# A change to a kernel

A Trainium2 kernel in raw Bass. Each change is traced through the code before it is run; then its result is given, and at the end why.

## The inputs

From the reference program:

~~~python
kernel_name = 'mk_gnn_resnorm_d4_gnn_r8_7e25ef'
~~~

The reference program's inputs, by name, type and shape:

~~~text
x: float32 [6250, 64]
src: int32 [206250]
dst: int32 [206250]
edge_attr_32: float32 [206250, 32]
edge_weight: float32 [206250]
edge_weight_n2: float32 [206250]
L0_gnn_W_low: float32 [64, 64]
L0_gnn_W_high: float32 [64, 64]
L0_gnn_W_mlp: float32 [64, 64]
L0_gnn_av_low: float32 [64, 1]
L0_gnn_av_high: float32 [64, 1]
L0_gnn_av_mlp: float32 [64, 1]
L0_gnn_att_vec: float32 [3, 3]
L1_gnn_u: float32 [16, 1]
L1_gnn_W1: float32 [97, 128]
L1_gnn_b1: float32 [128]
L1_gnn_W2: float32 [128, 64]
L1_gnn_b2: float32 [64]
L2_gnn_g: float32 [64, 256]
L2_gnn_mu: float32 [4, 2]
L2_gnn_sigma: float32 [4, 2]
L2_gnn_root: float32 [64, 64]
L2_gnn_bias: float32 [64]
L3_gnn_W1: float32 [64, 160]
L3_gnn_b1: float32 [64]
L3_gnn_W2: float32 [64, 64]
L3_gnn_b2: float32 [64]
L3_gnn_w_ih: float32 [192, 64]
L3_gnn_w_hh: float32 [192, 64]
L3_gnn_b_ih: float32 [192]
L3_gnn_b_hh: float32 [192]
~~~

## The kernel

This version passes the check below. Parts that the changes do not touch are left out, as marked.

~~~python
import concourse.bass as bass
from concourse import mybir
from contextlib import ExitStack
P = 128
CB = 32
BE = P * CB
SC = 10
SR = P * SC
NR = 4
SUB = 7
D = 64
F = 32
RW = F + 4
AT_DST, AT_LOW, AT_HIGH, AT_SRC = F, F + 1, F + 2, F + 3
HID = 128
W = 128
WS = 160
# ... lines 18 to 36 left out
    z.NT, z.NP, z.NB = tiles, tiles * P, tiles // TB
# ... lines 38 to 48 left out
def wait(eng, sem, value):
    if isinstance(value, int) and value <= 0:
        return
    eng.wait_ge(sem, value)
# ... lines 53 to 64 left out
    def sb(name, shape, dt=fp32):
        return ctx.enter_context(nc.sbuf_tensor(name, shape, dt))
    def ps(name, shape, dt=fp32):
        return ctx.enter_context(nc.psum_tensor(name, shape, dt))
    def sem(name):
        return nc.alloc_semaphore(name)
    return sb, ps, sem
def setup(nc, z, k, a):
    NBK = z.NBK
    with ExitStack() as ctx:
        sb, ps, sem = make(nc, ctx)
# ... lines 76 to 104 left out
        with nc.Block() as block:
# ... lines 106 to 125 left out
            def _(pool):
                pool.iota(iota_i[:, :], pattern=[[1, P]], base=0, channel_multiplier=0).then_inc(iotas, 1)
                pool.iota(iota_pi[:, :], pattern=[[0, 1]], base=0, channel_multiplier=1).then_inc(iotas, 1)
                pool.iota(n_at[:, :], pattern=[[1, NR * NBK]], base=0, channel_multiplier=0).then_inc(iotas, 1)
                pool.iota(steps_i[:, :], pattern=[[1, WS]], base=0, channel_multiplier=0).then_inc(iotas, 1)
# ... lines 131 to 140 left out
            def _(dve):
                v = nc.vector
                v.memset(k.acc0[:, :], 0.0)
                v.memset(k.most[:, :], -BIG)
                v.memset(k.total[:, :], 0.0)
                v.memset(k.cnt_grid[:, :], 0.0)
                dve.wait_ge(iotas, 4)
                v.tensor_copy(k.iota[:, :], iota_i[:, :])
# ... lines 149 to 174 left out
                v.tensor_scalar(steps[:, :], k.iota[0:1, 0:MW], float(WS), None, ALU.mult)
                v.tensor_scalar(k.shift[:, :], k.iota[0:1, 0:MW], float(WS), None, ALU.mult)
# ... lines 177 to 184 left out
                v.tensor_scalar(k.near[:, :], srcf[:, :], float(W), None, ALU.is_lt)
# ... lines 186 to 188 left out
                v.tensor_tensor(k.near[:, :], k.near[:, :], dstf[:, :], ALU.mult)
                v.tensor_reduce(windows[:, :], steps[:, :], AX, ALU.add)
                v.tensor_scalar(k.cell_at[:, :], k.iota[:, 0:NBK], float(z.cells), None, ALU.mult)
                v.tensor_scalar(k.sec_at[:, :], k.iota[:, 0:NBK], float(NR * SR), float(z.grid_rows), ALU.mult, ALU.add)
# ... lines 193 to 196 left out
def placing(nc, z, k, a):
    NT, NBK, HC = z.NT, z.NBK, CB // 2
    BK = 8
    with ExitStack() as ctx:
        sb, ps, sem = make(nc, ctx)
# ... lines 202 to 205 left out
        hot_lo = sb("hot_lo", [P, CB, P], bf16)
        hot_hi = sb("hot_hi", [P, CB, NT], bf16)
        upto = sb("upto", [P, CB, NT], bf16)
        last_b = sb("last_b", [P, 3, NT], bf16)
        last_f = sb("last_f", [P, 4, NT])
        ident_b = sb("ident_b", [P, P], bf16)
        prod = sb("prod", [P, HC, NT])
        rank = sb("rank", [P, CB])
        prim = sb("prim", [P, CB])
        sec = sb("sec", [P, CB])
        sums = sb("sums", [P, 2 * CB + NT])
        incl = sb("incl", [P, CB])
        pos = sb("pos", [P, CB])
        away = sb("away", [P, CB])
        grid = [sb(f"grid{j}", [P, NT, RW]) for j in range(3)]
# ... lines 221 to 227 stand in the diff
        ones16 = sb("ones16", [P, 1], bf16)
# ... lines 229 to 239 stand in the diff
        lo_in = sem("lo_in")
        grid_in = [sem(f"grid_in{j}") for j in range(3)]
        drel_out = [sem(f"drel_out{j}") for j in range(3)]
        (hot_ready, lo_hot_ready, upto_ready, found_ready, found_read, sec_ready, tot_ready, place_ready,
         val_ready, hot16_ready, sub_done, grid_used, drel_ready, deg_ready, ones16_set, batch_ready, last_ready, last_held, starts, deg_out) = (
            sem(n) for n in ("hot_ready", "lo_hot_ready", "upto_ready", "found_ready", "found_read",
                             "sec_ready", "tot_ready", "place_ready", "val_ready", "hot16_ready", "sub_done", "grid_used",
                             "drel_ready", "deg_ready", "ones16_set", "batch_ready", "last_ready", "last_held", "placing_starts", "deg_out"))
        NS = NT // SUB
        gv = a["pay_d"][0:z.grid_rows, :].rearrange("(b l s) w -> b l (s w)", l=P, s=NT)
        sv = a["pay_d"][z.grid_rows:z.grid_rows + z.sec_rows, :].rearrange("(b p r) w -> b p (r w)", p=P, r=NR * SC)
        fg = a["fill"][0:z.cells, :].rearrange("(l s) w -> l (s w)", l=P)
        fs = a["fill"][0:NR * SR, :].rearrange("(p r) w -> p (r w)", p=P)
        def two_back(body, b, i, j):
            if isinstance(b, int) and b < 2:
                return
            body(b - 2, i - (j < 2), (j + 1) % 3)
        with nc.Block() as block:
            @block.sync
            def _(sp):
                def load_grid(b, i, j):
                    sp.wait_ge(rows_out[j], i * (CB * 16) + CB * 16)
                    sp.sem_inc(starts, 1)
                    sp.wait_ge(grid_used, b + 1)
                    sp.sem_inc(starts, 1)
                    sp.dma_start(grid[j][:, :, :].rearrange("p s w -> p (s w)"),
                                 gv[at(b)].rearrange("b l w -> (b l) w")).then_inc(grid_in[j], 16)
                def stage(b, i, j):
                    wait(sp, lo_hot_ready, b)
                    sp.sem_inc(starts, 1)
                    sp.dma_start(lo_row[:, :], a["lo_d"][at(b), :].to_broadcast([P, BE])).then_inc(lo_in, 16)
                    wait(sp, rows_out[j], i * (CB * 16))
# ... lines 272 to 280 left out
                sp.wait_ge(starts, 4 * NBK)
            @block.gpsimd
            def _(pool):
                def stage(b, i, j):
                    pool.wait_ge(filled[j], i * 32 + 32)
                    pool.wait_ge(row_in[j], i * 16 + 16)
                    pool.wait_ge(place_ready, b + 1)
                    pool.sem_inc(k.pool_steps, 1)
                    for c in range(CB):
                        pool.indirect_dma_start(a["pay_d"][:, :], bass.IndirectOffsetOnAxis(ap=place[j][:, c:c + 1], axis=0),
                                                row[j][:, c, :], None).then_inc(rows_out[j], 16)
                over_thirds(pool, NBK, stage)
            @block.scalar
            def _(act):
                sc = nc.scalar
# ... lines 296 to 306 stand in the diff
                    if t < 3:
                        sc.activation(last_b[:, t, :], end, ACT.Copy).then_inc(last_ready, 1)
                    sc.activation(last_f[:, t, :], end, ACT.Copy).then_inc(last_held, 1)
                def keep_upto(b, h):
                    act.wait_ge(batch_ready, b * 4 + (2 * h + 2))
                    wait(act, found_ready, b * 2)
                    sc.activation(upto[:, h * HC:(h + 1) * HC, :].rearrange("p (q c) s -> p q (c s)", q=2),
                                  pair[h][:, :, 0:BK * NT], ACT.Copy).then_inc(upto_ready, 1)
                def stage(b, i, j):
                    last(b, 0)
                    last(b, 1)
                    keep_upto(b, 0)
                    last(b, 2)
                    last(b, 3)
                    keep_upto(b, 1)
# ... lines 322 to 333 left out
            def _(pe):
                mm = nc.tensor.matmul
                pe.wait_ge(ones16_set, 2)
                def counts(b):
                    pe.wait_ge(hot_ready, b * 2 + 2)
                    for h in range(2):
                        wait(pe, found_read, (b - 1) * 2 + (h + 1))
                        for q in range(2):
                            t = 2 * h + q
                            if t:
                                pe.wait_ge(last_ready, b * 3 + t)
                                mm(pair[h][:, q, 0:BK * NT].rearrange("p (n s) -> p n s", s=NT), ident_b[:, :],
                                   last_b[:, t - 1, :].unsqueeze(1).to_broadcast([P, BK, NT]), start=True, stop=False)
                            for c in range(BK):
                                e = h * HC + q * BK + c
                                last = mm(pair[h][:, q, c * NT:BK * NT].rearrange("p (n s) -> p n s", s=NT), hot_lo[:, e, :],
                                          hot_hi[:, e, :].unsqueeze(1).to_broadcast([P, BK - c, NT]),
                                          start=(t == 0 and c == 0), stop=(c == BK - 1))
                            last.then_inc(batch_ready, 1)
                def lookups(b, h):
                    pe.wait_ge(lo_hot_ready, b + 1)
                    pe.wait_ge(upto_ready, b * 2 + (h + 1))
                    for q in range(2):
                        for c in range(BK):
                            e = h * HC + q * BK + c
                            last = mm(pair[h][:, q, c * NT:(c + 1) * NT], lo_hot[:, e * P:(e + 1) * P], upto[:, e, :],
                                      start=True, stop=True)
                    last.then_inc(found_ready, 1)
                def totals(b):
                    pe.wait_ge(sec_ready, b + 1)
                    mm(tot[:, 0:CB], k.after[:, :], sec[:, :], start=True, stop=True)
                    mm(tot[:, CB:2 * CB], k.ones[:, :], sec[:, :], start=True, stop=True).then_inc(tot_ready, 1)
                def spread(b, u):
                    if u == 0:
                        wait(pe, deg_ready, b)
                    pe.wait_ge(val_ready, b * NS + (u + 1))
                    for s in range(SUB):
                        mm(win[:, :], val[u % 2][:, s, :], onehot[u % 2][:, s, :], start=(u == 0 and s == 0),
                           stop=(u == NS - 1 and s == SUB - 1))
                    pe.wait_ge(hot16_ready, b * NS + (u + 1))
                    mm(deg[:, :], ones16[:, :], hot16[u % 2][:, 0:512], start=(u == 0), stop=False)
                    mm(deg[:, 0:SUB * W - 512], ones16[:, :], hot16[u % 2][:, 512:SUB * W], start=False,
# ... lines 376 to 389 left out
            def _(dve):
# ... lines 391 to 394 left out
                v.tensor_copy(iota, k.iota[:, :])
                dve.drain()
                dve.sem_inc(grid_used, 3)
# ... lines 398 to 400 left out
                def hots(b):
                    v.tensor_tensor(hot_lo[:, :, :], iota.unsqueeze(1).to_broadcast([P, CB, P]),
                                    k.lo[:, at(b, CB)].unsqueeze(2).to_broadcast([P, CB, P]),
                                    ALU.is_equal).then_inc(hot_ready, 1)
                    v.tensor_tensor(hot_hi[:, :, :], iota[:, 0:NT].unsqueeze(1).to_broadcast([P, CB, NT]),
# ... lines 406 to 409 left out
                def ranks(b):
                    for h in range(2):
                        part = slice(h * HC, (h + 1) * HC)
                        dve.wait_ge(found_ready, b * 2 + (h + 1))
                        v.tensor_tensor(prod[:, :, :].rearrange("p (q c) s -> p q (c s)", q=2), pair[h][:, :, 0:BK * NT],
                                        hot_hi[:, part, :].rearrange("p (q c) s -> p q (c s)", q=2),
                                        ALU.mult).then_inc(found_read, 1)
                        dve.drain()
                        v.tensor_reduce(rank[:, part], prod[:, :, :], AX, ALU.add)
                        dve.drain()
                    v.scalar_tensor_tensor(out=prim[:, :], in0=rank[:, :], scalar=1.0, in1=k.near[:, at(b, CB)],
# ... lines 421 to 423 left out
                def places(b, i, j):
                    dve.wait_ge(tot_ready, b + 1)
                    v.tensor_copy(sums[:, 0:2 * CB], tot[:, :])
# ... lines 427 to 445 left out
                    wait(dve, rows_out[j], i * (CB * 16))
                    v.tensor_tensor(place[j][:, :], away[:, :], pos[:, :], ALU.add).then_inc(place_ready, 1)
                def open_grid(b, i, j):
                    dve.wait_ge(grid_in[j], i * 16 + 16)
                    v.tensor_copy(dst_f[:, :], grid[j][:, :, AT_DST].bitcast(i32))
# ... lines 451 to 453 left out
                    v.tensor_scalar(held[:, :], dst_f[:, :], float(z.n), None, ALU.is_lt)
                    v.tensor_copy(weight, grid[j][:, :, AT_LOW:AT_HIGH + 1])
                    dve.drain()
                    v.tensor_scalar(pen, held[:, :], -1.0, BIG, ALU.add, ALU.mult)
                    v.tensor_tensor(k.cnt_grid[:, :], k.cnt_grid[:, :], held[:, :], ALU.add)
                def messages(b, i, j, u):
                    s = slice(u * SUB, (u + 1) * SUB)
                    wait(dve, sub_done, b * NS + (u - 1))
                    v.tensor_tensor(onehot[u % 2][:, :, :], iota.unsqueeze(1).to_broadcast([P, SUB, W]),
                                    drel[j][:, s].unsqueeze(2).to_broadcast([P, SUB, W]), ALU.is_equal)
                    x = k.x[:, u * SUB * D:(u + 1) * SUB * D].rearrange("p (t d) -> p t d", d=D)
                    v.tensor_tensor(val[u % 2][:, :, 0:D], x, weight[:, s, 0:1].to_broadcast([P, SUB, D]),
                                    ALU.mult)
                    v.tensor_tensor(val[u % 2][:, :, D:2 * D], x,
                                    weight[:, s, 1:2].to_broadcast([P, SUB, D]), ALU.mult)
# ... lines 469 to 479 stand in the diff
                    v.tensor_reduce(deg_w[:, :], deg[:, :].rearrange("a (g w) -> a w g", g=4), AX, ALU.add)
                    dve.drain().then_inc(deg_ready, 1)
                    v.tensor_tensor(k_deg[:, bass.ds(col, W)], deg_w[:, :], k_deg[:, bass.ds(col, W)], ALU.add)
                def stage(b, i, j):
                    hots(b)
                    two_back(open_grid, b, i, j)
                    for u in range(NS):
                        if u == 3:
                            ranks(b)
                        if u == 5:
                            places(b, i, j)
                        two_back(lambda b, i, j: messages(b, i, j, u), b, i, j)
                    two_back(close_grid, b, i, j)
                over_thirds(dve, NBK, stage)
# ... lines 494 to 543 left out
def layer0_rest(nc, z, k, a):
    NBK = z.NBK
    with ExitStack() as ctx:
        sb, ps, sem = make(nc, ctx)
# ... lines 548 to 558 left out
        win = [ps(f"r0_win{j}", [P, 512])[:, 0:WS] for j in range(3)]
        deg_ps = [ps(f"r0_deg_ps{j}", [P, 512])[0:1, 0:3 * WS] for j in range(3)]
        deg_t = ps("r0_deg_t", [P, 512])[:, 0:z.NT]
        near = ps("r0_near_dve", [P, 512])
        steps = near[:, 0:WS]
        weight = [near[:, WS + j * 2 * SC:WS + (j + 1) * 2 * SC].rearrange("p (c q) -> p c q", q=2) for j in range(3)]
# ... lines 565 to 568 left out
        onehot_ready, hot16_ready, win_ready = ([sem(f"r0_{what}_ready{j}") for j in range(3)] for what in ("onehot", "hot16", "win"))
# ... lines 570 to 574 left out
        with nc.Block() as block:
# ... lines 576 to 604 left out
            def _(act):
                count = n_windows(act, k)
                def body(n, m, b, j, r):
                    before = windows_before(act, z, k, m)
                    with act.Fori(0, count) as w:
                        act.wait_ge(onehot_ready[j], before + m + w + 1)
                        nc.scalar.activation(hot16[j][:, :], onehot[j][:, :, :].rearrange("p c w -> p (c w)"),
                                             ACT.Copy).then_inc(hot16_ready[j], 1)
                over_rounds(act, z, k, body)
            @block.tensor
            def _(pe):
# ... lines 616 to 618 left out
                def body(n, m, b, j, r):
                    before = windows_before(pe, z, k, m)
                    with pe.Fori(0, count) as w:
                        pe.wait_ge(val_ready, n + 1)
                        pe.wait_ge(onehot_ready[j], before + m + w + 1)
                        for c in range(SC):
                            mm(win[j][:, :], val[j][:, c, :], onehot[j][:, c, :], start=(c == 0), stop=(c == SC - 1))
# ... lines 626 to 637 left out
            def _(dve):
# ... lines 639 to 649 left out
                def prepare(n, m, b, j):
                    dve.wait_ge(row_in[j], m * 16 + 16)
                    v.tensor_copy(dst_f[:, :], row[j][:, :, AT_DST].bitcast(i32))
                    v.tensor_copy(weight[j], row[j][:, :, AT_LOW:AT_HIGH + 1])
# ... lines 654 to 657 left out
                    v.tensor_tensor(val[j][:, :, 0:D], xs[j][:, :, :], weight[j][:, :, 0:1].to_broadcast([P, SC, D]),
                                    ALU.mult)
                    v.tensor_tensor(val[j][:, :, D:2 * D], xs[j][:, :, :],
                                    weight[j][:, :, 1:2].to_broadcast([P, SC, D]), ALU.mult)
# ... lines 662 to 664 left out
                def finish(n, m, b, j):
                    before = windows_before(dve, z, k, m)
                    with dve.Fori(0, count) as w:
# ... lines 668 to 670 left out
                        v.tensor_tensor(k.acc0[:, bass.ds(col, WS)], win[j][:, :], k.acc0[:, bass.ds(col, WS)], ALU.add)
# ... lines 672 to 680 left out
def norm_vector(nc, dve, k, y, s, b, eps_in, eps_out, done):
    v = nc.vector
    flat = k.x[:, bass.ds(b * (TB * D), TB * D)].rearrange("p (t d) -> p t d", d=D)
# ... lines 684 to 700 left out
    v.tensor_tensor(flat, y[:, :, :], mean.unsqueeze(2).to_broadcast([P, TB, D]), ALU.mult).then_inc(done, 1)
# ... lines 702 to 705 left out
def layer0_nodes(nc, z, k, a):
    with ExitStack() as ctx:
        sb, ps, sem = make(nc, ctx)
# ... lines 709 to 731 left out
        with nc.Block() as block:
            @block.sync
            def _(sp):
# ... lines 735 to 737 left out
                for n, w in enumerate((a["L0_gnn_av_low"], a["L0_gnn_av_high"], a["L0_gnn_av_mlp"])):
# ... lines 739 to 755 left out
            def _(act):
                sc = nc.scalar
                def stage(b):
                    sc.activation(agg[:, :], k.acc0[:, at(b, TB * P)], ACT.Copy).then_inc(staged, 1)
# ... lines 760 to 773 left out
            def _(pe):
                pe.wait_ge(consts_in, 16 * 7)
                with pe.Fori(0, z.NB) as b:
                    pe.wait_ge(staged, b + 1)
                    pe.wait_ge(xt_in, b * 16 + 16)
                    for t in range(TB):
                        col = slice(t * P, (t + 1) * P)
                        o = slice(t * D, (t + 1) * D)
# ... lines 782 to 831 left out
        sb, ps, sem = make(nc, ctx)
# ... lines 833 to 841 left out
def layer1_places(nc, z, k, a):
    NT = z.NT
    with ExitStack() as ctx:
        sb, ps, sem = make(nc, ctx)
# ... lines 846 to 852 left out
        total = ps("total_t", [P, 512])[:, 0:NT]
        sums, iotas = sem("place_sums"), sem("place_iotas")
        with nc.Block() as block:
            @block.tensor
            def _(pe):
                nc.tensor.matmul(below[:, :], k.after[:, :], k.cnt_sec[:, :], start=True, stop=True).then_inc(sums, 1)
                nc.tensor.matmul(total[:, :], k.ones[:, :], k.cnt_sec[:, :], start=True, stop=True).then_inc(sums, 1)
            @block.gpsimd
            def _(pool):
                pool.iota(steps_i[:, :], pattern=[[4096, z.pairs]], base=3 * 2048, channel_multiplier=0).then_inc(iotas, 1)
                pool.iota(trash_i[:, :], pattern=[[P, 3 * SC]], base=z.SR4, channel_multiplier=1).then_inc(iotas, 1)
            @block.vector
            def _(dve):
# ... lines 866 to 868 left out
                v.tensor_tensor_scan(incl[:, 1:NT + 1], k.ones[:, 0:NT], total[:, :], 0.0, ALU.mult, ALU.add)
# ... lines 870 to 894 left out
def layer1_scatter(nc, z, k, a):
    NT = z.NT
    with ExitStack() as ctx:
        sb, ps, sem = make(nc, ctx)
        row = [sb(f"s_row{j}", [P, SC, RW]) for j in range(3)]
        place = [sb(f"s_place{j}", [P, SC], i32) for j in range(3)]
        nothing = sb("s_nothing", [P, 4 * RW])
# ... lines 902 to 929 left out
        with nc.Block() as block:
# ... lines 931 to 973 left out
            def _(act):
                sc = nc.scalar
                def spread(n, j):
                    act.wait_ge(keys_ready, n + 1)
                    sc.activation(keys[:, :, :], key[j][:, :].unsqueeze(2).to_broadcast([P, SC, P]), ACT.Copy).then_inc(bc_in, 1)
                def copies(n):
                    act.wait_ge(turned_ready, n + 1)
                    sc.activation(lo_hot[:, 0:8 * P], turned[:, 0, :], ACT.Copy).then_inc(lo_hot_ready, 1)
                    sc.activation(lo_hot[:, 8 * P:SC * P], turned[:, 1, 0:2 * P], ACT.Copy).then_inc(lo_hot_ready, 1)
# ... lines 983 to 1019 left out
            def _(dve):
# ... lines 1021 to 1068 left out
                v.tensor_copy(numbers, k.iota[:, :])
# ... lines 1070 to 1080 left out
def layer1_scan(nc, z, k, a):
    TU = 4
    S = TU * P
    with ExitStack() as ctx:
        sb, ps, sem = make(nc, ctx)
# ... lines 1086 to 1101 left out
        with nc.Block() as block:
            @block.sync
            def _(sp):
                pairs = scan_pairs(sp, z, k)
                def step(j, b):
                    wait(sp, laid, j - 1)
                    wait(sp, key_laid, j - 1)
# ... lines 1109 to 1113 left out
            def _(pool):
# ... lines 1115 to 1121 left out
                def step(j, b):
                    pool.wait_ge(ld_in[b], (j - b) * 32 + 64)
                    wait(pool, turned, j - 1)
# ... lines 1125 to 1136 left out
            def _(pe):
                def turn_back(j, b):
                    pe.wait_ge(scanned, j * 2 + 2)
                    wait(pe, st_ready, j * 2)
                    for s, scan in enumerate((sums[b], maxs[b])):
# ... lines 1142 to 1144 left out
                def step(j, b):
                    pe.wait_ge(laid, j + 1)
                    pe.wait_ge(key_laid, j + 1)
                    wait(pe, keys_ready, j)
                    wait(pe, scanned, (j - 1) * 2)
# ... lines 1150 to 1159 left out
            def _(act):
                sc = nc.scalar
                def copy_out(j, b):
# ... lines 1163 to 1165 left out
                    for s in range(2):
                        sc.activation(st[b][:, :, :, s * F:(s + 1) * F].rearrange("p q i f -> p i q f"),
                                      back[:, s, :].rearrange("p (i q f) -> p i q f", q=4, f=F), ACT.Copy).then_inc(st_ready, 1)
                def scan_inputs(j, b):
                    act.wait_ge(turned, j + 1)
                    wait(act, same_ready, j)
                    if isinstance(j, int) and j == 0:
                        sc.activation(keys[0][:, 0:1], k.ones[:, 0:1], ACT.Copy, scale=-1.0)
                    else:
                        sc.activation(keys[b][:, 0:1], keys[1 - b][:, S:S + 1], ACT.Copy)
                    sc.activation(keys[b][:, 1:S + 1], key_t[:, :], ACT.Copy).then_inc(keys_ready, 1)
                    act.wait_ge(same_ready, j + 1)
                    wait(act, scanned, (j - 1) * 2)
                    sc.activation(cut[b][:, :], same[b][:, :], ACT.Copy, bias=-BIG, scale=BIG).then_inc(cut_ready, 1)
                    if not (isinstance(j, int) and j < 1):
                        copy_out(j - 1, 1 - b)
                def step(j, b):
                    act.wait_ge(ld_in[b], (j - b) * 32 + 64)
                    rows = ld[b][:, :, :].rearrange("p q (i w) -> p i q w", w=RW)
                    sc.activation(key_w[b][:, :, :, :], rows[:, :, :, AT_SRC:AT_SRC + 1].bitcast(i32).to_broadcast([P, TU, 4, F]),
                                  ACT.Copy).then_inc(key_laid, 1)
# ... lines 1187 to 1193 left out
            def _(dve):
                v = nc.vector
                def step(j, b):
# ... lines 1197 to 1199 left out
                    wait(dve, back_ready, j - 1)
# ... lines 1201 to 1208 left out
def layer1_nodes(nc, z, k, a):
    Z = 3 * F + 2
    with ExitStack() as ctx:
        sb, ps, sem = make(nc, ctx)
# ... lines 1213 to 1226 left out
        tmp = sb("l1_tmp", [P, TB, 2 * F])
# ... lines 1228 to 1237 left out
        with nc.Block() as block:
# ... lines 1239 to 1255 left out
            def _(dve):
# ... lines 1257 to 1275 left out
                def features(b):
                    total = k.total[:, at(b, TB * F)].rearrange("p (t f) -> p t f", f=F)
                    most = k.most[:, at(b, TB * F)].rearrange("p (t f) -> p t f", f=F)
                    v.tensor_copy(zb[:, :, 0:F], total)
                    v.tensor_copy(zb[:, :, F:2 * F], most)
                    for q in range(4):
                        part = ends[:, at(b, TB), :] if q == 3 else edge[:, q, :].unsqueeze(1).to_broadcast([P, TB, 2 * F])
                        dve.drain()
                        v.tensor_tensor(tmp[:, :, 0:F], in_q[:, at(b, TB), q:q + 1].to_broadcast([P, TB, F]), part[:, :, 0:F],
                                        ALU.mult)
                        v.tensor_tensor(tmp[:, :, F:2 * F], pen_q[:, at(b, TB), q:q + 1].to_broadcast([P, TB, F]),
                                        part[:, :, F:2 * F], ALU.add)
                        dve.drain()
                        v.tensor_tensor(zb[:, :, 0:F], zb[:, :, 0:F], tmp[:, :, 0:F], ALU.add)
                        v.tensor_tensor(zb[:, :, F:2 * F], zb[:, :, F:2 * F], tmp[:, :, F:2 * F], ALU.max)
# ... lines 1291 to 1311 left out
            def _(pe):
                pe.wait_ge(consts_in, 16 * 5)
                with pe.Fori(0, z.NB) as b:
# ... lines 1315 to 1319 left out
                    for h, (t0, t1_) in enumerate(halves):
# ... lines 1321 to 1327 left out
            def _(act):
                sc = nc.scalar
                with act.Fori(0, z.NB) as b:
                    act.wait_ge(zt_ready, b + 1)
                    for h, (t0, t1_) in enumerate(halves):
                        sc.activation(zt[:, t0 * P:t1_ * P], zt_ps[:, h, 0:(t1_ - t0) * P], ACT.Copy).then_inc(zt_copied, 1)
                    act.wait_ge(ht_ready, b + 1)
                    for h, (t0, t1_) in enumerate(halves):
# ... lines 1336 to 1341 left out
        sb, ps, sem = make(nc, ctx)
# ... lines 1343 to 1351 left out
def layer2_tables(nc, z, k, a):
    with ExitStack() as ctx:
        sb, ps, sem = make(nc, ctx)
# ... lines 1355 to 1366 left out
        with nc.Block() as block:
# ... lines 1368 to 1378 left out
            def _(act):
# ... lines 1380 to 1383 left out
                def keep(b, s):
                    source = left[b % 2] if s else scaled[b % 2][:, :, :, :].rearrange("p t k d -> p (t k d)")
                    nc.scalar.activation(k.y[s][:, b * TB:(b + 1) * TB, :].rearrange("p t w -> p (t w)"), source[:, :],
                                         ACT.Copy).then_inc(part_ready, 1)
# ... lines 1388 to 1395 left out
            def _(dve):
# ... lines 1397 to 1429 left out
                def rest(b, s, source):
                    part = k.y[s][:, b * TB:(b + 1) * TB, :].rearrange("p t w -> p (t w)")
                    dve.wait_ge(part_ready, 3 * b + s + 1)
                    v.tensor_tensor(left[b % 2][:, :], source, part, ALU.subtract).then_inc(left_ready, 1)
# ... lines 1434 to 1441 left out
def layer2_edges(nc, z, k, a):
    NBK, NT = z.NBK, z.NT
    NS = NT // SUB
    with ExitStack() as ctx:
        sb, ps, sem = make(nc, ctx)
# ... lines 1447 to 1450 left out
        hot = [sb(f"g_hot{u}", [P, SUB, W], bf16) for u in range(NS)]
# ... lines 1452 to 1455 left out
        win = ps("g_win", [P, 2, 512])
# ... lines 1457 to 1467 left out
        with nc.Block() as block:
# ... lines 1469 to 1497 left out
            def _(pe):
                mm = nc.tensor.matmul
                count = n_windows(pe, k)
                def body(n, m, b, j, r):
                    before = windows_before(pe, z, k, n)
                    pe.wait_ge(fast_read, n + 1)
                    for u in range(NS):
                        pe.wait_ge(hot_ready, n * NS + (u + 1))
                        for s in range(SUB):
                            t = u * SUB + s
                            for h in range(2):
                                for q in range(3):
                                    last = mm(win[:, h, 0:W], k.y[q][:, t, h * P:(h + 1) * P], hot[u][:, s, :],
# ... lines 1511 to 1527 left out
            def _(act):
# ... lines 1529 to 1531 left out
                def body(n, m, b, j, r):
                    act.wait_ge(turned, n + 1)
                    act.wait_ge(stored[j], m * 16 + 16)
                    nc.scalar.activation(drow[j][:, :], drel_t[:, :], ACT.Copy).then_inc(copied, 1)
# ... lines 1536 to 1543 left out
            def _(dve):
# ... lines 1545 to 1548 left out
                def hots(n, m, j):
                    dve.wait_ge(drel_in[j], m * 16 + 16)
                    for u in range(NS):
                        dve.wait_ge(hot_used, n * NS + (u + 1))
                        v.tensor_tensor(hot[u][:, :, :], k.iota[:, :].unsqueeze(1).to_broadcast([P, SUB, W]),
                                        drel[j][:, u * SUB:(u + 1) * SUB].unsqueeze(2).to_broadcast([P, SUB, W]),
# ... lines 1555 to 1573 left out
                def body(n, m, b, j, r):
# ... lines 1575 to 1579 left out
                    for h, acc in enumerate((k.acc0, k.acc1)):
                        v.tensor_tensor(acc[:, bass.ds(base, W)], win[:, h, 0:W], acc[:, bass.ds(base, W)], ALU.add)
                    dve.drain().then_inc(fast_read, 1)
                    with dve.Fori(0, count) as w:
# ... lines 1584 to 1586 left out
                        for h, acc in enumerate((k.acc0, k.acc1)):
# ... lines 1588 to 1593 left out
def layer2_nodes(nc, z, k, a):
    with ExitStack() as ctx:
        sb, ps, sem = make(nc, ctx)
# ... lines 1597 to 1611 left out
        with nc.Block() as block:
# ... lines 1613 to 1620 left out
            def _(act):
                sc = nc.scalar
                def stage(b):
                    sc.activation(xs[:, :], k.x[:, at(b, TB * D)], ACT.Copy).then_inc(staged, 1)
                    sc.activation(agg[:, 0, :], k.acc0[:, at(b, TB * P)], ACT.Copy).then_inc(staged, 1)
                    sc.activation(agg[:, 1, :], k.acc1[:, at(b, TB * P)], ACT.Copy).then_inc(staged, 1)
                def block_(b, more):
                    act.wait_ge(turned, b + 1)
                    for h, (t0, t1_) in enumerate(halves):
                        sc.activation(xt[:, t0 * P:t1_ * P], xt_ps[:, h, 0:(t1_ - t0) * P], ACT.Copy).then_inc(xt_ready, 1)
# ... lines 1631 to 1636 left out
            def _(pe):
                pe.wait_ge(consts_in, 16 * 4)
                pe.sem_inc(products_read, 1)
                with pe.Fori(0, z.NB) as b:
                    pe.wait_ge(staged, b * 3 + 3)
                    pe.wait_ge(products_read, b + 1)
                    for i in range(TB):
                        col = slice(i * P, (i + 1) * P)
                        o = slice(i * D, (i + 1) * D)
                        for kk in range(4):
                            half = slice((kk % 2) * D, (kk % 2 + 1) * D)
# ... lines 1648 to 1658 left out
            def _(dve):
                v = nc.vector
                dve.wait_ge(consts_in, 16 * 4)
                with dve.Fori(0, z.NB) as b:
                    dve.drain()
                    dve.wait_ge(mm, b + 1)
                    part = lambda kk: pb[:, kk, 0:TB * D].rearrange("p (t d) -> p t d", d=D)
                    for kk in range(4):
                        v.tensor_tensor(y[:, :, :] if kk == 0 else t[:, :, :], part(kk),
# ... lines 1668 to 1674 left out
                    v.tensor_tensor(y[:, :, :], part(4), y[:, :, :], ALU.add).then_inc(products_read, 1)
# ... lines 1676 to 1684 left out
        sb, ps, sem = make(nc, ctx)
# ... lines 1686 to 1689 left out
def layer3_tables(nc, z, k, a):
    with ExitStack() as ctx:
        sb, ps, sem = make(nc, ctx)
# ... lines 1693 to 1709 left out
        with nc.Block() as block:
            @block.sync
            def _(sp):
# ... lines 1713 to 1726 left out
                for b in range(2):
                    wait(sp, parts_out[b], (z.NB + 1 - b) // 2 * 16)
# ... lines 1729 to 1731 left out
            def _(dve):
# ... lines 1733 to 1737 left out
                for b in range(z.NB):
                    part, q = parts[b % 2], k.pq[:, b * TB:(b + 1) * TB, D:2 * D]
                    wait(dve, parts_out[b % 2], b // 2 * 16)
                    dve.wait_ge(pq_ready, 2 * (b + 1))
                    v.tensor_copy(part[:, :, 0, :], q)
                    dve.drain()
                    v.tensor_tensor(left[:, :, :], q, part[:, :, 0, :], ALU.subtract)
                    dve.drain()
                    v.tensor_copy(part[:, :, 1, :], left[:, :, :])
                    dve.drain()
                    v.tensor_tensor(left[:, :, :], left[:, :, :], part[:, :, 1, :], ALU.subtract)
                    dve.drain()
                    v.tensor_copy(part[:, :, 2, :], left[:, :, :]).then_inc(parts_ready, 1)
            @block.scalar
            def _(act):
                sc = nc.scalar
                for b in range(z.NB):
                    wait(act, turned, b)
                    sc.activation(xs[:, :], k.x[:, b * TB * D:(b + 1) * TB * D], ACT.Copy).then_inc(staged, 1)
                    act.wait_ge(turned, b + 1)
                    wait(act, products, b)
                    for h, (t0, t1_) in enumerate(halves):
                        sc.activation(xt[0:D, t0 * P:t1_ * P], xt_ps[:, h, 0:(t1_ - t0) * P], ACT.Copy).then_inc(xt_ready, 1)
                    act.wait_ge(products, b + 1)
                    for h, (t0, t1_) in enumerate(halves):
                        sc.activation(k.pq[:, b * TB + t0:b * TB + t1_, :],
                                      pq_ps[:, h, 0:(t1_ - t0) * P].rearrange("p (t d) -> p t d", d=P), ACT.Copy).then_inc(pq_ready, 1)
            @block.tensor
            def _(pe):
                pe.wait_ge(consts_in, 16 * 3)
                pe.wait_ge(one_set, 3)
                for b in range(z.NB):
                    pe.wait_ge(staged, b + 1)
                    wait(pe, xt_ready, 2 * b)
# ... lines 1772 to 1776 left out
                    wait(pe, pq_ready, 2 * b)
# ... lines 1778 to 1781 left out
def layer3_edges(nc, z, k, a):
    NBK, NT = z.NBK, z.NT
    NS = NT // SUB
    SA = 4
    SB = SUB - SA
    LAG = 3
    RING = LAG + 1
    with ExitStack() as ctx:
        sb, ps, sem = make(nc, ctx)
        grid = sb("m_grid", [P, NT, RW])
        drel = [sb(f"m_drel{j}", [P, NT]) for j in range(3)]
        row = [sb(f"m_row{j}", [P, SC, RW]) for j in range(3)]
        q_win = [sb(f"m_q_win{j}", [W, 3 * D], bf16) for j in range(3)]
# ... lines 1795 to 1797 left out
        hot = [sb(f"m_hot{u}", [P, SUB, W], bf16) for u in range(NS)]
        hot_t = [sb(f"m_hot_t{j}", [W, NT * P], bf16) for j in range(3)]
        ea_t = [sb(f"m_ea_t{u}", [P, 2 * P]) for u in range(2)]
        hid = [sb(f"m_hid{u}", [P, SUB * D]) for u in range(3)]
        left = [sb(f"m_left{u}", [P, SUB * D]) for u in range(RING)]
        parts = [sb(f"m_parts{u}", [P, SUB, 4 * D], bf16) for u in range(RING)]
# ... lines 1804 to 1814 left out
        win = ps("m_win", [P, 512])[:, 0:W]
        win_s = ps("m_win_s", [P, 512])[0:D, 0:WS]
        drel_in, row_in, x_in, q_in = ([sem(f"m_{what}_in{j}") for j in range(3)] for what in ("drel", "row", "x", "q"))
        grid_in = sem("m_grid_in")
# ... lines 1819 to 1827 left out
        with nc.Block() as block:
            @block.sync
            def _(sp):
# ... lines 1831 to 1835 left out
                def load_drow(n, j):
                    sp.dma_start(hot_t[j][:, :], a["drow_d"][at(n)].rearrange("n s p -> n (s p)").to_broadcast([W, NT * P])).then_inc(drow_in[j], 16)
                def load_grid(n, b):
                    sp.wait_ge(kept, n + 1)
                    sp.sem_inc(k.sync_steps, 1)
                    sp.dma_start(grid[:, :, :].rearrange("p s w -> p (s w)"),
                                 gv[at(b)].rearrange("b l w -> (b l) w")).then_inc(grid_in, 16)
                def body(n, m, b, j, r):
# ... lines 1844 to 1850 left out
                    sp.dma_start(q_win[j][:, :], a["parts_d"][bass.ds(base, W), :]).then_inc(q_in[j], 16)
# ... lines 1852 to 1876 left out
            def _(pe):
# ... lines 1878 to 1884 left out
                def turn_in(n, j, u):
                    pe.wait_ge(copied, n * (2 * NS) + (2 * u + 1 if u else 3))
                    first, second = u * SUB * F, (u * SUB + SA) * F
                    turn(ea_ps[u % 2][:, 0:P], ea[j][:, first:first + SA * F], k.ident[:, :])
                    turn(ea_ps[u % 2][0:SB * F, P:2 * P], ea[j][:, second:second + SB * F], k.ident[:, :]).then_inc(turned, 1)
                def before_relu(n, j, u):
# ... lines 1891 to 1895 left out
                    for first, size, o in ((0, SA, 0), (SA, SB, P)):
                        mm(out[:, first * D:(first + size) * D], ea_t[u % 2][0:size * F, o:o + P], w_four[0:size * F, 0:size * D],
                           start=True, stop=False)
                        for s in range(first, first + size):
                            for q in range(3):
                                last = mm(out[:, s * D:(s + 1) * D], hot_t[j][:, (u * SUB + s) * P:(u * SUB + s + 1) * P],
# ... lines 1902 to 1904 left out
                def reduce(n, u):
# ... lines 1906 to 1909 left out
                    for s in range(SUB):
                        end = u == NS - 1 and s == SUB - 1
                        def high():
                            return mm(win[:, :], parts[u % RING][:, s, 0:2 * D], hot[u][:, s, :], start=(u == 0 and s == 0), stop=end)
# ... lines 1914 to 1964 left out
            def _(act):
                sc = nc.scalar
                def copies(n, u):
                    act.wait_ge(turned, n * NS + (u + 1))
                    act.wait_ge(pre_ready, n * NS + (u + NS))
                    sc.activation(ea_t[u % 2][:, 0:P], ea_ps[u % 2][:, 0:P], ACT.Copy).then_inc(copied, 1)
                    sc.activation(ea_t[u % 2][0:SB * F, P:2 * P], ea_ps[u % 2][0:SB * F, P:2 * P], ACT.Copy).then_inc(copied, 1)
# ... lines 1972 to 1975 left out
                def middle(n, u):
                    act.wait_ge(left_ready, n * NS + (u + 1))
                    sc.activation(parts[u % RING][:, :, D:2 * D], left[u % RING][:, :].rearrange("p (s d) -> p s d", d=D), ACT.Copy).then_inc(mid_ready, 1)
                def keep(n, j):
                    act.wait_ge(grid_in, n * 16 + 16)
                    sc.activation(ea[j][:, :].rearrange("p (s f) -> p s f", f=F), grid[:, :, 0:F], ACT.Copy).then_inc(kept, 1)
# ... lines 1982 to 1984 left out
                def body(n, m, b, j, r):
                    copies(n, 0)
                    for u in range(NS):
                        if u + 1 < NS:
                            copies(n, u + 1)
                        if u == 1:
                            act.wait_ge(row_in[j], m * 16 + 16)
                            act.wait_ge(pre_s_ready, n + 1)
                            sc.activation(ea_row[:, :].rearrange("p (c f) -> p c f", f=F), row[j][:, :, 0:F], ACT.Copy).then_inc(row_kept, 1)
                        if u == 6:
                            keep(n + 1, (j + 1) % 3)
                        if u == 3:
                            act.wait_ge(turned_s, n + 1)
                            sc.activation(ea_s[:, 0:2 * P], pre_s[:, 0, 0:2 * P], ACT.Copy).then_inc(copied_s, 1)
                            sc.activation(ea_s[0:2 * F, 2 * P:3 * P], pre_s[0:2 * F, 0, 2 * P:3 * P], ACT.Copy).then_inc(copied_s, 1)
# ... lines 2000 to 2008 left out
            def _(dve):
                v = nc.vector
                v.memset(w_four[:, :], 0.0).then_inc(consts_set, 1)
                for part in parts:
                    v.memset(part[:, :, 3 * D:4 * D], 0.0).then_inc(consts_set, 1)
# ... lines 2014 to 2021 left out
                def add_src(n, u):
                    dve.wait_ge(pre_ready, n * NS + (u + NS + 2))
                    v.tensor_tensor(hid[u % 3][:, :].rearrange("p (s d) -> p s d", d=D),
                                    pre[u % 2][:, 0:SUB * D].rearrange("p (s d) -> p s d", d=D),
                                    k.pq[:, u * SUB:(u + 1) * SUB, 0:D], ALU.add).then_inc(added, 1)
# ... lines 2027 to 2058 left out
                def body(n, m, b, j, r):
# ... lines 2060 to 2099 left out
                    v.tensor_tensor(k.acc0[:, bass.ds(base, W)], win[:, :], k.acc0[:, bass.ds(base, W)], ALU.add).then_inc(fast_ready, 1)
# ... lines 2101 to 2103 left out
def layer3_nodes(nc, z, k, a):
    GT = 4 * D
    with ExitStack() as ctx:
        sb, ps, sem = make(nc, ctx)
# ... lines 2108 to 2128 left out
        with nc.Block() as block:
# ... lines 2130 to 2146 left out
            def _(act):
                sc = nc.scalar
                def stage(b):
                    sc.activation(xs[:, :], k.x[:, at(b, TB * D)], ACT.Copy).then_inc(staged, 1)
                    sc.activation(hs[:, :], k.acc0[:, at(b, TB * P)], ACT.Copy).then_inc(staged, 1)
                    sc.activation(dg[:, :], deg[:, at(b, TB * P)], ACT.Copy).then_inc(staged, 1)
                def copies(b):
                    act.wait_ge(turned, b + 1)
                    for h, (t0, t1_) in enumerate(halves):
                        sc.activation(xt[0:D, t0 * P:t1_ * P], xt_ps[:, h, 0:(t1_ - t0) * P], ACT.Copy).then_inc(copied, 1)
                        sc.activation(agg[0:D, t0 * P:t1_ * P], agg_ps[:, h, 0:(t1_ - t0) * P], ACT.Copy).then_inc(copied, 1)
# ... lines 2158 to 2228 left out
        sb, ps, sem = make(nc, ctx)
# ... lines 2230 to 2242 left out
        sb, ps, sem = make(nc, ctx)
# ... lines 2244 to 2249 left out
        k.before = sb("before", [P, P])
        k.after = sb("after", [P, P])
        k.iota = sb("iota", [P, P])
# ... lines 2253 to 2286 left out
                k.total = sb("total", [P, z.NT * F])
                k.most = sb("most", [P, z.NT * F])
# ... lines 2289 to 2301 left out
def kernel(**inputs):
# ... lines 2303 to 2327 left out
    most = max(z.cells, NR * SR)
# ... lines 2329 to 2355 left out
~~~

## The check

Each version is built for the chip and then run in the instruction-level simulator with its race detector on. The run must end, and the outputs must be finite and agree with the reference within bounds. A version can fail by a data race, a semaphore race, a deadlock, NaN or inf, wrong values, a read of memory that it has not written, or a refusal by the build. The simulator fills memory that was never written with NaN and refuses most reads of bytes that still belong to an earlier tile.

## Change 1, to the kernel above

~~~diff
--- before.py
+++ after.py
@@ -221,7 +221,6 @@
         dst_f = sb("dst_f", [P, NT])
         drel = [sb(f"drel{j}", [P, NT]) for j in range(3)]
         held = sb("held", [P, NT])
-        tmp = sb("tmp", [P, NT, F])
         val = [sb(f"val{j}", [P, SUB, 2 * D]) for j in range(2)]
         onehot = [sb(f"onehot{j}", [P, SUB, W]) for j in range(2)]
         hot16 = [sb(f"hot16{j}", [P, SUB * W], bf16) for j in range(2)]
@@ -229,11 +228,14 @@
         deg_w = sb("deg_w", [1, W])
         k_deg = sb("deg_of", [1, z.NC])
         pair = [ps(f"pair{h}", [P, 2, 512]) for h in range(2)]
-        win = ps("win", [P, 512])[:, 0:W]
         deg = ps("deg", [P, 512])[0:1, :]
-        tot = ps("tot", [P, 512])[:, 0:2 * CB]
         near = ps("near_dve", [P, 512])
-        iota, pen, weight = near[:, 0:P], near[:, P:P + NT], near[:, 2 * P:2 * P + 2 * NT].rearrange("p (s q) -> p s q", q=2)
+        iota, pen = near[:, 0:P], near[:, P:P + NT]
+        weight = near[:, P + NT:P + 3 * NT].rearrange("p (s q) -> p s q", q=2)
+        tot, win = near[:, P + 3 * NT:P + 3 * NT + 2 * CB], near[:, 512 - W:512]
+        attr = ps("attr", [P, 512])[:, 0:2 * SUB * F].rearrange("p (h s f) -> p h s f", h=2, f=F)
+        tmp = ps("tmp", [P, 512])[:, 0:2 * SUB * F].rearrange("p (h s f) -> p h s f", h=2, f=F)
+        attr_ready, attr_used = sem("attr_ready"), sem("attr_used")
         filled = [sem(f"filled{j}") for j in range(3)]
         row_in = [sem(f"row_in{j}") for j in range(3)]
         rows_out = [sem(f"rows_out{j}") for j in range(3)]
@@ -296,11 +298,21 @@
                 def keep(b, i, j):
                     act.wait_ge(drel_ready, b + 1)
                     act.dma_start(a["drel_d"][at(b)].rearrange("b p s -> (b p) s"), drel[j][:, :]).then_inc(drel_out[j], 16)
+                def attrs(b, i, j, u):
+                    if u != 1:
+                        wait(act, attr_used, b * NS + max(u - 1, 0))
+                    sc.activation(attr[:, u % 2], grid[j][:, u * SUB:(u + 1) * SUB, 0:F], ACT.Copy).then_inc(attr_ready, 1)
                 def mark(b, i, j):
                     for u in range(NS):
+                        if u == NS - 1:
+                            act.wait_ge(grid_in[j], i * 16 + 16)
+                            attrs(b, i, j, 0)
+                            attrs(b, i, j, 1)
                         act.wait_ge(val_ready, b * NS + (u + 1))
                         sc.activation(hot16[u % 2][:, :], onehot[u % 2][:, :, :].rearrange("p s w -> p (s w)"),
                                       ACT.Copy).then_inc(hot16_ready, 1)
+                    for u in range(2, NS):
+                        attrs(b, i, j, u)
                 def last(b, t):
                     act.wait_ge(batch_ready, b * 4 + (t + 1))
                     end = pair[t // 2][:, t % 2, (BK - 1) * NT:BK * NT]
@@ -469,11 +481,18 @@
                     dve.drain().then_inc(val_ready, 1)
                 def close_grid(b, i, j):
                     base = dve.value_load(k.base_i[0:1, at(b)], min_val=0, max_val=z.n)
-                    v.tensor_tensor(k.total[:, :].rearrange("p (s f) -> p s f", f=F), grid[j][:, :, 0:F],
-                                    k.total[:, :].rearrange("p (s f) -> p s f", f=F), ALU.add)
-                    v.tensor_tensor(tmp[:, :, :], grid[j][:, :, 0:F], pen.unsqueeze(2).to_broadcast([P, NT, F]), ALU.add)
-                    dve.drain().then_inc(grid_used, 1)
-                    v.tensor_tensor(k.most[:, :], k.most[:, :], tmp[:, :, :].rearrange("p s f -> p (s f)"), ALU.max)
+                    for u in range(NS):
+                        s = slice(u * SUB, (u + 1) * SUB)
+                        total = k.total[:, :].rearrange("p (s f) -> p s f", f=F)[:, s]
+                        most = k.most[:, :].rearrange("p (s f) -> p s f", f=F)[:, s]
+                        dve.wait_ge(attr_ready, b * NS + (u + 1))
+                        v.tensor_tensor(tmp[:, u % 2], grid[j][:, s, 0:F], pen[:, s].unsqueeze(2).to_broadcast([P, SUB, F]), ALU.add)
+                        v.tensor_tensor(total, attr[:, u % 2], total, ALU.add).then_inc(attr_used, 1)
+                        if u == NS - 1:
+                            dve.drain().then_inc(grid_used, 1)
+                        else:
+                            dve.drain()
+                        v.tensor_tensor(most, most, tmp[:, u % 2], ALU.max)
                     dve.wait_ge(sub_done, b * NS + NS)
                     col = base.with_bounds(min_val=0, max_val=z.n)
                     v.tensor_tensor(k.acc0[:, bass.ds(col, W)], win[:, :], k.acc0[:, bass.ds(col, W)], ALU.add)
~~~

### Trace

1. The diff, hunk by hunk.
 - SBUF `tmp` [P, NT, F] is removed.
 - PSUM tensors `win` and `tot` lose their own banks and become column ranges of `near`, beside `iota`, `pen` and `weight`. `weight` moves to column P + NT.
 - New PSUM tensors `attr` and `tmp` are [P, 512], each used as two halves of SUB*F columns. New semaphores are `attr_ready` and `attr_used`.
 - ScalarE gains `attrs`, called inside and after `mark`, which copies grid attributes into `attr`.
 - `close_grid` on VectorE becomes a loop over NS sub-blocks that uses `attr` and `tmp`. `grid_used` is raised at the last sub-block.

2. Space. Before, `pair` held 2 x 2 banks and `win`, `deg`, `tot`, `near` one each: 8. After, `pair` holds 4 and `deg`, `near`, `attr`, `tmp` one each: 8. Each `attr` or `tmp` view is 2 x 7 x 32 = 448 columns, inside 512. PSUM fits exactly, and SBUF shrinks.

3. Do the ranges inside `near` overlap? The definition of NT is not printed. BK*NT columns of a 512-wide bank force NT <= 64, and it is taken as a multiple of SUB (NS = NT // SUB). At NT = 63, `iota` is 0..127, `pen` 128..190, `weight` 191..316, `tot` 317..380 and `win` 384..511. The columns are disjoint for every allowed NT. The bank, however, is now common to all five.

4. Operand legality. `v.tensor_tensor(tmp[:, u % 2], grid..., pen...)` has one PSUM input. The `total` add takes `attr` from PSUM and `total` from SBUF. The `most` max takes `tmp` from PSUM and `most` from SBUF. No instruction has two PSUM tensor inputs, and the PSUM writes are fp32. These are legal.

5. Can the new ScalarE waits deadlock? For grid block 0, `attrs` 0 waits for `attr_used` >= 0 and `attrs` 1 has no wait, so `attr_ready` reaches 2 before `close_grid` needs it. VectorE then uses u=0 and raises `attr_used` to 1, which releases `attrs(2)` (max(2-1,0) = 1). u=3 needs 2, and the last trip, u = NS-1, needs NS-2. In block 1, `attrs` 0 waits for `attr_used` >= NS, which the NS increments of block 0 reach; `attrs` 1 follows it in program order. `grid_in[j]` does not depend on this block's `close_grid`. Each trip has its producer earlier, so the printed handshake does not stall.

6. Can `grid[j]` be refilled too early? `grid_used` is raised by a drain after the last `attr_ready` wait and the last `tmp` add. The ScalarE reads of `grid[j]` have therefore completed too. `load_grid` waits for `grid_used` >= b + 1, which closes this.

7. The two halves of `attr` form one bank. After VectorE's u=0 add, `attr_used` = 1 releases ScalarE's `attrs(2)`, which writes `attr[:, 0]`. VectorE then waits only for `attr_ready` >= 2, already met, and reads `attr[:, 1]` in its u=1 add. Are that write and that read ordered? No wait lies between them: `attrs(2)` needs only u=0 done, and VectorE's u=1 needs only `attrs(1)`. The columns are disjoint, but bank and quadrants are the same. The Trainium skill's PSUM page says that any two of TensorE, ScalarE and VectorE accessing one bank and quadrant at once collide, disjoint columns included. This is an unordered bank conflict.

8. Now `win` in `near`. Take the first real grid block, b=0, reached at stage 2 through `two_back`. `messages` u=0 reads `iota` and `weight` and ends with `dve.drain().then_inc(val_ready, 1)`. PE's `spread(0, 0)` then passes `pe.wait_ge(val_ready, b * NS + (u + 1))` with value 1 and runs SUB matmuls into `win`, in the `near` bank over 128 partitions.

9. Is VectorE held off meanwhile? `messages` u=1 has `wait(dve, sub_done, b * NS + (u - 1))`, which is 0 for b=0, u=1. Nothing blocks. It reads `iota` for `onehot[1]` and `weight` for `val[1]`, both in the `near` bank, while PE writes `win`. On trip u=4, VectorE waits for `sub_done` >= 3, so `spread` 3 may still be writing. Before the change `win` had a bank of its own and this overlap was harmless. The double buffering of `val` and `onehot` exists to allow exactly this overlap, so nothing orders the pair.

10. Does the same bank also spoil the accumulation? `spread` opens one group with `start=(u == 0 and s == 0)` and closes it at u = NS-1. `totals` issues two matmuls into `tot` with `start=True`. By the skill's PSUM page, such a start clears the written-bits of the whole 2 KiB bank in the quadrants written, and a later non-start matmul then overwrites. So where does `totals` fall?

11. PE's calling order is left out, but the semaphores fix the relevant part. `messages` u=2 waits for `sub_done` >= b*NS + 1, so `spread` 0 is done before `ranks` at u=3; this takes `sec_ready` to be raised by or after `ranks`, whose line is not printed. At u=5, `places` waits for `tot_ready` >= b + 1 before `messages` 5 supplies `val` for `spread` 5. `tot_ready` comes from `totals`, so `totals` lies between `spread` 0 and `spread` 5 of the open group.

12. Effect: the bits of `win` are cleared mid-group. The next `spread` matmul, with start=False, overwrites the partial sum of the first sub-blocks. On a chip `k.acc0` then receives finite but short sums. Even without collisions, the aggregate would be wrong.

13. `tot` brings the same exposure: PE's writes to it go to the bank where VectorE reads `iota`. After `ranks`, VectorE may run `messages` 3 and 4 before `places` waits for `tot_ready`, so those reads are unordered with `totals`. `hots` of a later stage also reads `iota`.

14. Weighing. Space, operand rules, the semaphore handshake and the grid refill hold on the printed lines. Two faults come from putting PE outputs into VectorE's constant bank: an unordered PE write against VectorE reads (steps 8 and 9), met from the first `spread`, and a cleared accumulation group (steps 10 to 12). `attr` adds a third, ScalarE against VectorE (step 7). The bank conflict is met during execution at the first grid block. The forecast is a race on a PSUM bank.

Verdict before the run: it fails with a data race (chance of passing: 3 in 100).

### Result

The version failed with a data race.

~~~text
PsumBankConflict: PSUM bank conflict (core 0): DVE READ(near_dve) and the earlier PE WRITE(near_dve) both use PSUM bank 5, partitions 0-31, and nothing orders them: the earlier instruction is PE instruction #212 and engine DVE is only synchronized with PE instructions through #138.
Prior Instruction I-1593 :  PE Matmult out=[dt.float32@near_dve_set+384:[[512, 128], [1, 128]]] in=[dt.float32@onehot0_set+768:[[896, 128], [1, 128]], dt.float32@val0_set+768:[[896, 128], [1, 128]]] start_tensor_calc=False stop_tensor_calc=False tile_size=(128, 128) tile_position=(0, 0) 
Current Instruction I-2515 : DVE TensorTensor out=[dt.float32@onehot1_set:[[896, 128], [1, 896]]] in=[dt.float32@near_dve_set:[[512, 128], [0, 7], [1, 128]], dt.float32@drel0_set+7:[[49, 128], [1, 7], [0, 128]]] op=AluOpType.is_equal 
~~~

## Trying a fix

Steps 8 and 9 found it: the PE matmul at `near_dve_set+384` is `win` for `onehot0`, s=6; DVE reads `iota` for `onehot1` at `drel0_set+7`, u=1. Steps 7, 10 and 13 need curing too: banks without concurrent engines, and `attr` strictly alternated.

~~~diff
--- before.py
+++ after.py
@@ -229,11 +229,12 @@
         k_deg = sb("deg_of", [1, z.NC])
         pair = [ps(f"pair{h}", [P, 2, 512]) for h in range(2)]
+        win = ps("win", [P, 512])[:, 0:W]
         deg = ps("deg", [P, 512])[0:1, :]
         near = ps("near_dve", [P, 512])
         iota, pen = near[:, 0:P], near[:, P:P + NT]
         weight = near[:, P + NT:P + 3 * NT].rearrange("p (s q) -> p s q", q=2)
-        tot, win = near[:, P + 3 * NT:P + 3 * NT + 2 * CB], near[:, 512 - W:512]
-        attr = ps("attr", [P, 512])[:, 0:2 * SUB * F].rearrange("p (h s f) -> p h s f", h=2, f=F)
-        tmp = ps("tmp", [P, 512])[:, 0:2 * SUB * F].rearrange("p (h s f) -> p h s f", h=2, f=F)
+        tot = pair[1][:, 1, BK * NT:BK * NT + 2 * CB]
+        attr = ps("attr", [P, 512])[:, 0:SUB * F].rearrange("p (s f) -> p s f", f=F)
+        tmp = near[:, P + 3 * NT:P + 3 * NT + SUB * F].rearrange("p (s f) -> p s f", f=F)
         attr_ready, attr_used = sem("attr_ready"), sem("attr_used")
         filled = [sem(f"filled{j}") for j in range(3)]
@@ -300,7 +301,6 @@
                     act.dma_start(a["drel_d"][at(b)].rearrange("b p s -> (b p) s"), drel[j][:, :]).then_inc(drel_out[j], 16)
                 def attrs(b, i, j, u):
-                    if u != 1:
-                        wait(act, attr_used, b * NS + max(u - 1, 0))
-                    sc.activation(attr[:, u % 2], grid[j][:, u * SUB:(u + 1) * SUB, 0:F], ACT.Copy).then_inc(attr_ready, 1)
+                    wait(act, attr_used, b * NS + u)
+                    sc.activation(attr, grid[j][:, u * SUB:(u + 1) * SUB, 0:F], ACT.Copy).then_inc(attr_ready, 1)
                 def mark(b, i, j):
                     for u in range(NS):
@@ -308,9 +308,8 @@
                             act.wait_ge(grid_in[j], i * 16 + 16)
                             attrs(b, i, j, 0)
-                            attrs(b, i, j, 1)
                         act.wait_ge(val_ready, b * NS + (u + 1))
                         sc.activation(hot16[u % 2][:, :], onehot[u % 2][:, :, :].rearrange("p s w -> p (s w)"),
                                       ACT.Copy).then_inc(hot16_ready, 1)
-                    for u in range(2, NS):
+                    for u in range(1, NS):
                         attrs(b, i, j, u)
                 def last(b, t):
@@ -487,11 +486,12 @@
                         most = k.most[:, :].rearrange("p (s f) -> p s f", f=F)[:, s]
                         dve.wait_ge(attr_ready, b * NS + (u + 1))
-                        v.tensor_tensor(tmp[:, u % 2], grid[j][:, s, 0:F], pen[:, s].unsqueeze(2).to_broadcast([P, SUB, F]), ALU.add)
-                        v.tensor_tensor(total, attr[:, u % 2], total, ALU.add).then_inc(attr_used, 1)
+                        dve.drain()
+                        v.tensor_tensor(tmp, grid[j][:, s, 0:F], pen[:, s].unsqueeze(2).to_broadcast([P, SUB, F]), ALU.add)
+                        v.tensor_tensor(total, attr, total, ALU.add).then_inc(attr_used, 1)
                         if u == NS - 1:
                             dve.drain().then_inc(grid_used, 1)
                         else:
                             dve.drain()
-                        v.tensor_tensor(most, most, tmp[:, u % 2], ALU.max)
+                        v.tensor_tensor(most, most, tmp, ALU.max)
                     dve.wait_ge(sub_done, b * NS + NS)
                     col = base.with_bounds(min_val=0, max_val=z.n)
~~~

Banks remain eight: `pair` four, `win`, `deg`, `near`, `attr`. With NT = 49, `tmp` ends at column 499 of VectorE's own bank and `tot` at 456 of a `pair` bank, idle between `ranks` and the next `hots`. `attr` alternates, with its second copy moved after `mark`'s last `hot16`. The added drain guards the single `tmp`. The main risk is `sec_ready`, likely raised after the `pair` reads in left-out lines. Chance of passing: 85 in 100.

The patched version passed the check.

The run confirms that the patched version meets no conflict in the simulator; it was not run on a chip. The patch cures the fault by separating the engines' banks. It gives up the packing of `win` into `near`, the second halves of `attr` and `tmp`, the separate bank of `tmp`, and the overlap of ScalarE's copy with VectorE's read. The place of `sec_ready` was guessed at left-out lines. No run tested the added drain or the `attr` and `tot` hunks alone.

## Why change 1 failed

The rule comes from the message and from the Trainium skill's PSUM page: two engines that access one bank and quadrant at once collide, disjoint columns included. Before the change `win` had a bank of its own, so VectorE could prepare a sub-block during `spread` without an ordering wait.

On a chip such an overlap raises an error and can return wrong reads, so it would be harmed whenever the two accesses coincide. Not run on a chip.

The trace in hindsight. Steps 8 and 9 decided it. Step 1 slips in one detail: it has `attrs` called inside and after `mark`, but every call is inside `mark`, the later ones after its first loop; nothing rests on it. The last sentence of step 13 adds no exposure: VectorE reaches `hots` of a later stage only after `dve.wait_ge(tot_ready, b + 1)` in `places`, so that read of `iota` is ordered after `totals`. Steps 10 to 12 were not put to the test, since the simulator stopped first; step 11 rested on left-out lines for `sec_ready`, and said so. In the patched version `tot` no longer shares a bank with `win`, so the cleared group is gone, and step 13's exposure goes with `tot` leaving `near`. Step 7's pair on `attr` was not reached either; the patched version has one `attr` buffer and `wait(act, attr_used, b * NS + u)`, which makes each write follow the previous read.

To carry over. When PSUM tensors are packed into one bank to free another, check every pair of engines that touches the same 32-partition quadrant of that bank for an ordering wait, even on disjoint columns; a double-buffered handshake that lets a matmul run one trip behind VectorE gives none.
